# Full fused layer in raw Bass: gated linear-recurrence mixer, layer norm, top-2 expert routing, block-wise expert FFN and final layer norm, pipelined over four 2048-token chunks

A Trainium2 kernel in raw Bass, reviewed for correctness before it was run.

## The reference

~~~python
import numpy as np
import jax
import jax.numpy as jnp
def _softmax(x, axis=-1):
    return jax.nn.softmax(x, axis=axis)
def _gelu(x):
    return jax.nn.gelu(x, approximate=True)
def _silu(x):
    return jax.nn.silu(x)
def _sigmoid(x):
    return jax.nn.sigmoid(x)
def _layernorm(x, axis=-1, eps=1e-05):
    m = jnp.mean(x, axis=axis, keepdims=True)
    v = jnp.var(x, axis=axis, keepdims=True)
    return (x - m) / jnp.sqrt(v + eps)
def _scatter_add(tgt, idx, src, axis=0):
    return tgt.at[idx].add(src)
def _segment_sum(src, seg, n):
    return jax.ops.segment_sum(src, seg, n)
kernel_name = 'mk_seq_postln_d1_jaxref_r8_dfd1be'
def setup_inputs(seed: int=0):
    np.random.seed(seed)
    _w = jnp.asarray
    def _L0_attn_setup():
        import jax, jax.numpy as jnp
        import numpy as np
        EPS = 1e-06
        def _rmsnorm(x, w):
            ms = jnp.mean(jnp.square(x), axis=-1, keepdims=True)
            return x * jax.lax.rsqrt(ms + EPS) * w
        key = jax.random.key(seed)
        k1, k2, k3 = jax.random.split(key, 3)
        B, T, D = (4, 512, 128)
        d_inner = D
        x = jax.random.normal(k1, (B, T, D), dtype=jnp.float32)
        w_norm = jnp.ones((D,), dtype=jnp.float32)
        W_in = jax.random.normal(k2, (D, 3 * d_inner), dtype=jnp.float32) / np.sqrt(D)
        lambda_log = jnp.full((d_inner,), -0.5, dtype=jnp.float32)
        W_out = jax.random.normal(k3, (d_inner, D), dtype=jnp.float32) / np.sqrt(d_inner)
        return {'x': x, 'w_norm': w_norm, 'W_in': W_in, 'lambda_log': lambda_log, 'W_out': W_out}
    _L0_attn_in = _L0_attn_setup()
    def _L0_ffn_setup():
        import jax, jax.numpy as jnp
        import numpy as np
        HIDDEN = 128
        INTER = 256
        NUM_EXPERTS = 8
        TOPK = 2
        STD = 0.02
        key = jax.random.key(seed)
        k1, k2, k3, k4 = jax.random.split(key, 4)
        return {'hidden_states': jax.random.normal(k1, (1, 256, HIDDEN), dtype=jnp.float32), 'w1': jax.random.normal(k2, (NUM_EXPERTS, 2 * INTER, HIDDEN), dtype=jnp.float32) * STD, 'w2': jax.random.normal(k3, (NUM_EXPERTS, HIDDEN, INTER), dtype=jnp.float32) * STD, 'router_w': jax.random.normal(k4, (NUM_EXPERTS, HIDDEN), dtype=jnp.float32) * STD}
    _L0_ffn_in = _L0_ffn_setup()
    _d = {'L0_attn_x': _L0_attn_in['x'], 'L0_attn_w_norm': _L0_attn_in['w_norm'], 'L0_attn_W_in': _L0_attn_in['W_in'], 'L0_attn_lambda_log': _L0_attn_in['lambda_log'], 'L0_attn_W_out': _L0_attn_in['W_out'], 'L0_ffn_w1': _L0_ffn_in['w1'], 'L0_ffn_w2': _L0_ffn_in['w2'], 'L0_ffn_router_w': _L0_ffn_in['router_w']}
    _x0 = _d['L0_attn_x']
    _d['L0_attn_x'] = jax.random.normal(jax.random.fold_in(jax.random.key(seed), 1), (8, 1024, 128), dtype=_x0.dtype)
    del _x0
    return _d
def reference(L0_attn_x, L0_attn_w_norm, L0_attn_W_in, L0_attn_lambda_log, L0_attn_W_out, L0_ffn_w1, L0_ffn_w2, L0_ffn_router_w):
    def _L0_attn_ref(x, w_norm, W_in, lambda_log, W_out):
        import jax, jax.numpy as jnp
        import numpy as np
        EPS = 1e-06
        def _rmsnorm(x, w):
            ms = jnp.mean(jnp.square(x), axis=-1, keepdims=True)
            return x * jax.lax.rsqrt(ms + EPS) * w
        B, T, D = x.shape
        residual = x
        x_norm = _rmsnorm(x, w_norm)
        proj = jnp.einsum('btd,de->bte', x_norm, W_in)
        gate_a, gate_r, v = jnp.split(proj, 3, axis=-1)
        a = jax.nn.sigmoid(gate_a)
        r = jax.nn.sigmoid(gate_r)
        v = jax.nn.gelu(v, approximate=False)
        lam = jax.nn.sigmoid(lambda_log)
        u = (1.0 - a) * (r * v) * lam
        a_t = jnp.swapaxes(a, 0, 1)
        u_t = jnp.swapaxes(u, 0, 1)
        def step(h, au):
            at, ut = au
            h = at * h + ut
            return (h, h)
        h0 = jnp.zeros((B, a.shape[-1]), dtype=x.dtype)
        _, ys = jax.lax.scan(step, h0, (a_t, u_t))
        y = jnp.swapaxes(ys, 0, 1)
        return residual + jnp.einsum('bte,ed->btd', y, W_out)
    def _L0_ffn_ref(hidden_states, w1, w2, router_w):
        import jax, jax.numpy as jnp
        import numpy as np
        HIDDEN = 128
        INTER = 256
        NUM_EXPERTS = 8
        TOPK = 2
        STD = 0.02
        orig_shape = hidden_states.shape
        dtype = hidden_states.dtype
        x = hidden_states.reshape(-1, orig_shape[-1])
        E = w1.shape[0]
        gating = x @ router_w.T
        probs = jax.nn.softmax(gating.astype(jnp.float32), axis=-1)
        topk_w, sel = jax.lax.top_k(probs, TOPK)
        topk_w = topk_w.astype(dtype)
        combine = (jax.nn.one_hot(sel, E, dtype=dtype) * topk_w[..., None]).sum(axis=1)
        h = jnp.einsum('td,eid->tei', x, w1)
        gate = jax.nn.silu(h[..., :INTER])
        y = h[..., INTER:] * gate
        out = jnp.einsum('tei,ehi,te->th', y, w2, combine)
        return out.reshape(orig_shape)
    x = L0_attn_x
    x = _layernorm(x + _L0_attn_ref(x, L0_attn_w_norm, L0_attn_W_in, L0_attn_lambda_log, L0_attn_W_out), axis=-1)
    x = _layernorm(x + _L0_ffn_ref(x, L0_ffn_w1, L0_ffn_w2, L0_ffn_router_w), axis=-1)
    return x
_drawn_inputs = setup_inputs
def setup_inputs(seed=0):
    import zlib
    import numpy as np
    out = dict(_drawn_inputs(seed))
    spreads = {'L0_attn_w_norm': (1.0, 0.6), 'L0_attn_lambda_log': (-0.5, 0.6)}
    factors = {'L0_ffn_w1': 8.0, 'L0_ffn_w2': 8.0, 'L0_ffn_router_w': 8.0}
    for name, (base, spread) in spreads.items():
        noise = np.random.default_rng([zlib.crc32(name.encode()), seed]).standard_normal(out[name].shape)
        drawn = base * np.exp(spread * noise) if base else spread * noise
        out[name] = jnp.asarray(drawn.astype(out[name].dtype))
    for name, factor in factors.items():
        out[name] = (out[name] * factor).astype(out[name].dtype)
    return out
~~~

## The kernel

A first version; none has passed the check yet.

The kernel computes the whole layer over 8192 tokens in four chunks, with hand-placed semaphores on five engines. Each chunk is mixed, normalised and routed. Its tokens are then sorted by expert into 128-row blocks through indirect DMA, run through the experts in a four-stage software pipeline, gathered back, weighted and normalised. The mixer and router of chunk c+1 run before the experts of chunk c, and the combine of a chunk is put off by one more expert phase so that its gathers are hidden. Buffers that live across these phases are rotated by chunk number.

~~~python
import concourse.bass as bass
from concourse import mybir
from contextlib import ExitStack
F32 = mybir.dt.float32
BF16 = mybir.dt.bfloat16
I32 = mybir.dt.int32
ALU = mybir.AluOpType
ACT = mybir.ActivationFunctionType
AX = mybir.AxisListType
P = 128
D = 128
E = 8
INTER = 256
TOKENS = 8 * 1024
CHUNK = 2048
CHUNKS = TOKENS // CHUNK
TILES = CHUNK // P
GROUP = 512
GROUPS = CHUNK // GROUP
TPG = GROUP // P
SEQ_GROUPS = 1024 // GROUP
MAX_BLOCKS = 2 * TILES + E
RING = 4
RMS_EPS = 1e-6
LN_EPS = 1e-5
LOWEST = -3.0e38
RSQRT_MAGIC = float(0x5F3759DF)
def moe_layer(nc, x, w_norm, w_in, lambda_log, w_out, w1, w2, router_w, out):
    x_rows = x.rearrange("b t d -> (b t) d")
    out_rows = out.rearrange("b t d -> (b t) d")
    def chunk_view(rows, c):
        return rows[c * CHUNK:(c + 1) * CHUNK, :].rearrange("(g p j) d -> p g (j d)", p=P, j=TPG)
    def group_view(rows, c, g):
        r0 = c * CHUNK + g * GROUP
        return rows[r0:r0 + GROUP, :].rearrange("(p j) d -> p (j d)", j=TPG)
    x1_dram = [nc.dram_tensor(f"x1_rows_{c}", [CHUNK, D], F32, kind="Internal").ap() for c in range(CHUNKS)]
    slot_dram = [nc.dram_tensor(f"slot_rows_{c}", [MAX_BLOCKS * P, D], F32, kind="Internal").ap()
                 for c in range(CHUNKS)]
    with ExitStack() as ctx:
        def sb(name, shape, dt=F32):
            return ctx.enter_context(nc.sbuf_tensor(name, shape, dt))
        def bank(name):
            return ctx.enter_context(nc.psum_tensor(name, [P, 512], F32))
        def sem(name):
            return ctx.enter_context(nc.semaphore(name))
        w_in_raw = sb("w_in_raw", [P, 3 * D])
        w_in_sb = sb("w_in_sb", [P, 3 * D])
        w_out_sb = sb("w_out_sb", [P, D])
        w_norm_sb = sb("w_norm_sb", [P, 1])
        lam_log = sb("lam_log", [P, 1])
        lam = sb("lam", [P, 1])
        w_out_raw = sb("w_out_raw", [P, D])
        router_t = sb("router_t", [P, E])
        w1_raw = sb("w1_raw", [P, E * 4, P])
        w2_raw = sb("w2_raw", [P, E * 2, P])
        w1_t = sb("w1_t", [P, E * 2 * INTER])
        w2_t = sb("w2_t", [P, 2, E * D])
        ident = sb("ident", [P, P])
        before = sb("before", [P, P], BF16)
        ones = sb("ones", [P, P], BF16)
        lane_iota = sb("lane_iota", [P, P], BF16)
        block_iota = sb("block_iota", [P, 3, MAX_BLOCKS], BF16)
        token_parts = sb("token_parts", [P, TILES, 3, MAX_BLOCKS], BF16)
        first_key = sb("first_key", [P, TILES, E])
        block_no = sb("block_no", [P, MAX_BLOCKS, E])
        x_in = sb("x_in", [P, 2, TILES, D])
        square_junk = sb("square_junk", [P, TILES, D])
        sumsq = sb("sumsq", [P, TILES])
        rms_inv = sb("rms_inv", [P, TILES])
        nr_half = sb("nr_half", [P, TILES])
        nr_tmp = sb("nr_tmp", [P, TILES])
        nr_int = sb("nr_int", [P, TILES], I32)
        x_norm = sb("x_norm", [P, 2, GROUP])
        x_norm_t = sb("x_norm_t", [P, 2, GROUP])
        tanh_a = sb("tanh_a", [P, 2, GROUP])
        tanh_r = sb("tanh_r", [P, 2, GROUP])
        gelu_v = sb("gelu_v", [P, 2, GROUP])
        gate_a = sb("gate_a", [P, GROUP])
        u1 = sb("u1", [P, GROUP])
        u2 = sb("u2", [P, GROUP])
        state = sb("state", [P, 2, GROUP])
        z = sb("z", [P, TILES, D])
        stats = sb("stats", [P, TILES, 6])
        mean = sb("mean", [P, TILES])
        mean_diff = sb("mean_diff", [P, TILES])
        var = sb("var", [P, TILES])
        rstd = sb("rstd", [P, TILES])
        neg_mean_rstd = sb("neg_mean_rstd", [P, TILES])
        x1 = [sb(f"x1_{k}", [P, TILES, D]) for k in range(3)]
        x1_t = sb("x1_t", [P, 2, GROUP])
        logits = sb("logits", [P, TILES, E])
        top1 = sb("top1", [P, TILES])
        top2 = sb("top2", [P, TILES])
        top_gap = [sb(f"top_gap_{k}", [P, TILES]) for k in range(2)]
        route_a = sb("route_a", [P, TILES, E])
        route_b = sb("route_b", [P, TILES])
        pick = sb("pick", [P, 2, TILES, E])
        picked = sb("picked", [P, TILES + 1, E], BF16)
        shifted = [sb(f"shifted_{k}", [P, TILES, E]) for k in range(2)]
        exp_logits = [sb(f"exp_logits_{k}", [P, TILES, E]) for k in range(2)]
        exp_gap = [sb(f"exp_gap_{k}", [P, TILES]) for k in range(2)]
        weight = sb("weight", [P, 2, TILES])
        count_i = sb("count_i", [P, E], I32)
        blocks_of = sb("blocks_of", [P, E])
        block_end = sb("block_end", [P, E])
        slot_base = sb("slot_base", [P, E])
        one_row = sb("one_row", [P, E])
        slot_f = sb("slot_f", [P, 2, TILES])
        slot_i = [sb(f"slot_i_{k}", [P, 2, TILES], I32) for k in range(3)]
        part_i = sb("part_i", [P, 2, 2 * TILES], I32)
        slot_block = sb("slot_block", [P, 2 * TILES])
        slot_lane = sb("slot_lane", [P, 2 * TILES])
        ended = sb("ended", [P, MAX_BLOCKS, E])
        expert_f = sb("expert_f", [P, MAX_BLOCKS])
        w1_at = [sb(f"w1_at_{k}", [P, MAX_BLOCKS], I32) for k in range(2)]
        w2_at = [sb(f"w2_at_{k}", [P, MAX_BLOCKS], I32) for k in range(2)]
        lane_hot = sb("lane_hot", [P, 2, P], BF16)
        block_hot = sb("block_hot", [P, 2, 3, MAX_BLOCKS], BF16)
        token_pj = sb("token_pj", [P, MAX_BLOCKS])
        token_ps = sb("token_ps", [P, 3, MAX_BLOCKS])
        token_of = [sb(f"token_of_{k}", [P, MAX_BLOCKS], I32) for k in range(2)]
        xg = [sb(f"xg_{k}", [P, D]) for k in range(RING)]
        xg_t = sb("xg_t", [P, 2, P])
        silu = sb("silu", [P, 2, INTER])
        y = sb("y", [P, 2, INTER])
        y_t = sb("y_t", [P, 2, INTER])
        rows_out = sb("rows_out", [P, RING, D])
        og = sb("og", [P, 2, TILES, D])
        s = sb("s", [P, TILES, D])
        half_s = sb("half_s", [P, 2, D])
        fin = sb("fin", [P, TILES, D])
        ps_t = bank("ps_t")
        ps_a = bank("ps_a")
        ps_r = bank("ps_r")
        ps_v = bank("ps_v")
        ps_o = bank("ps_o")
        ps_y = bank("ps_y")
        ps_u = bank("ps_u")
        ps_q = bank("ps_q")
        ps_h = [ps_a, ps_r]
        ps_x = ps_v
        ps_logits = ps_q[:, 0:TILES * E].rearrange("p (i e) -> p i e", e=E)
        ps_rank = ps_q[:, 0:(TILES + 1) * E].rearrange("p (i e) -> p i e", e=E)
        ps_token = ps_q[:, 0:3 * MAX_BLOCKS].rearrange("p (a b) -> p a b", a=3)
        w_ready = sem("w_ready")
        experts_in = sem("experts_in")
        consts_ready = sem("consts_ready")
        consts_step = sem("consts_step")
        lam_ready = sem("lam_ready")
        x_loaded = [sem(f"x_loaded_{k}") for k in range(2)]
        sumsq_ready = sem("sumsq_ready")
        xn_ready = sem("xn_ready")
        xn_turned = sem("xn_turned")
        xn_t_ready = sem("xn_t_ready")
        proj_ready = sem("proj_ready")
        gates_ready = sem("gates_ready")
        state_ready = sem("state_ready")
        mixed = sem("mixed")
        z_ready = sem("z_ready")
        x1_ready = sem("x1_ready")
        x1_stored = [sem(f"x1_stored_{c}") for c in range(CHUNKS)]
        x1_turned = sem("x1_turned")
        x1_t_ready = sem("x1_t_ready")
        logits_done = sem("logits_done")
        shifted_ready = sem("shifted_ready")
        exps_ready = sem("exps_ready")
        picked_ready = sem("picked_ready")
        rank_ready = sem("rank_ready")
        experts_known = sem("experts_known")
        hot_ready = sem("hot_ready")
        hot_used = sem("hot_used")
        token_sum = sem("token_sum")
        tokens_known = sem("tokens_known")
        w_turned = sem("w_turned")
        w_t_ready = sem("w_t_ready")
        xg_ready = [sem(f"xg_ready_{k}") for k in range(RING)]
        xg_turned = sem("xg_turned")
        xg_t_ready = sem("xg_t_ready")
        h_ready = sem("h_ready")
        silu_ready = sem("silu_ready")
        y_ready = sem("y_ready")
        y_turned = sem("y_turned")
        y_t_ready = sem("y_t_ready")
        u_ready = sem("u_ready")
        rows_ready = sem("rows_ready")
        rows_stored = [sem(f"rows_stored_{k}") for k in range(RING)]
        og_ready = [sem(f"og_ready_{g}") for g in range(GROUPS)]
        s_done = sem("s_done")
        fin_ready = sem("fin_ready")
        out_stored = [sem(f"out_stored_{c}") for c in range(CHUNKS)]
        dve_step = sem("dve_step")
        block = ctx.enter_context(nc.Block())
        @block.sync
        def _(sp):
            def load_x(c):
                if c >= 2:
                    sp.wait_ge(z_ready, GROUPS * (c - 1))
                sp.dma_start(x_in[:, c % 2, :, :].rearrange("p (g j) d -> p g (j d)", j=TPG),
                             chunk_view(x_rows, c)).then_inc(x_loaded[c % 2], 16)
            def store_x1(c):
                for g in range(GROUPS):
                    sp.wait_ge(x1_ready, GROUPS * c + g + 1)
                    sp.dma_start(group_view(x1_dram[c], 0, g),
                                 x1[c % 3][:, g * TPG:(g + 1) * TPG, :].rearrange("p j d -> p (j d)")
                                 ).then_inc(x1_stored[c], 16)
            def store_block(c, b, k):
                sp.wait_ge(rows_ready, MAX_BLOCKS * c + b + 1)
                sp.dma_start(slot_dram[c][bass.ds(b * P, P), :], rows_out[:, k, :]).then_inc(rows_stored[k], 16)
            def store_out(c):
                for g in range(GROUPS):
                    sp.wait_ge(fin_ready, GROUPS * c + g + 1)
                    sp.dma_start(group_view(out_rows, c, g),
                                 fin[:, g * TPG:(g + 1) * TPG, :].rearrange("p j d -> p (j d)")
                                 ).then_inc(out_stored[c], 16)
            def store_blocks(c):
                with sp.Fori(0, MAX_BLOCKS // RING) as q:
                    for k in range(RING):
                        store_block(c, q * RING + k, k)
            load_x(0)
            with nc.allow_non_contiguous_dma(reason="the router's 1024 weights, once"):
                sp.dma_start(router_t[:], router_w.rearrange("e d -> d e")).then_inc(w_ready, 16)
            sp.dma_start(w_in_raw[:], w_in).then_inc(w_ready, 16)
            sp.dma_start(w_norm_sb[:], w_norm.rearrange("(d o) -> d o", o=1)).then_inc(w_ready, 16)
            sp.dma_start(lam_log[:], lambda_log.rearrange("(d o) -> d o", o=1)).then_inc(w_ready, 16)
            sp.dma_start(w_out_raw[:], w_out).then_inc(w_ready, 16)
            load_x(1)
            sp.dma_start(w1_raw[:], w1.rearrange("e (k p) d -> p (e k) d", p=P)).then_inc(experts_in, 16)
            sp.dma_start(w2_raw[:].rearrange("p (e k) i -> p e (k i)", k=2), w2.rearrange("e p i -> p e i")).then_inc(experts_in, 16)
            store_x1(0)
            for c in range(CHUNKS):
                if c + 2 < CHUNKS:
                    load_x(c + 2)
                if c + 1 < CHUNKS:
                    store_x1(c + 1)
                store_blocks(c)
                if c >= 1:
                    store_out(c - 1)
            store_out(CHUNKS - 1)
            for c in range(CHUNKS):
                sp.wait_ge(out_stored[c], 16 * GROUPS)
        @block.gpsimd
        def _(gp):
            nc.gpsimd.memset(ident[:], 0.0).then_inc(consts_step, 1)
            nc.gpsimd.memset(before[:], 1.0).then_inc(consts_step, 1)
            gp.wait_ge(consts_step, 2)
            nc.gpsimd.affine_select(out=ident[:], in_=ident[:], compare_op=ALU.not_equal, fill=1.0, base=0,
                                    pattern=[[-1, P]], channel_multiplier=1).then_inc(consts_ready, 1)
            nc.gpsimd.affine_select(out=before[:], in_=before[:], compare_op=ALU.is_gt, fill=0.0, base=0,
                                    pattern=[[1, P]], channel_multiplier=-1).then_inc(consts_ready, 1)
            nc.gpsimd.memset(ones[:], 1.0).then_inc(consts_ready, 1)
            nc.gpsimd.memset(one_row[:], 1.0).then_inc(consts_ready, 1)
            nc.gpsimd.memset(picked[:], 0.0).then_inc(consts_ready, 1)
            small = dict(allow_small_or_imprecise_dtypes=True)
            nc.gpsimd.iota(lane_iota[:], pattern=[[1, P]], base=0, channel_multiplier=0, **small).then_inc(consts_ready, 1)
            nc.gpsimd.iota(block_iota[:], pattern=[[0, 3], [1, MAX_BLOCKS]], base=0, channel_multiplier=0,
                           **small).then_inc(consts_ready, 1)
            nc.gpsimd.iota(token_parts[:, :, 0, :], pattern=[[0, TILES], [0, MAX_BLOCKS]], base=0,
                           channel_multiplier=1, **small).then_inc(consts_ready, 1)
            for i in range(TILES):
                for part, value in ((1, i % TPG), (2, i // TPG)):
                    nc.gpsimd.memset(token_parts[:, i, part, :], float(value)).then_inc(consts_ready, 1)
            nc.gpsimd.iota(first_key[:], pattern=[[0, TILES], [-1, E]], base=E, channel_multiplier=0,
                           **small).then_inc(consts_ready, 1)
            nc.gpsimd.iota(block_no[:], pattern=[[1, MAX_BLOCKS], [0, E]], base=0, channel_multiplier=0,
                           **small).then_inc(consts_ready, 1)
            def gather_blocks(c):
                gp.wait_ge(x1_stored[c], 16 * GROUPS)
                gp.wait_ge(tokens_known, c + 1)
                for b in range(MAX_BLOCKS):
                    n = MAX_BLOCKS * c + b
                    if n >= RING:
                        gp.wait_ge(xg_turned, n - RING + 1)
                    gp.indirect_dma_start(xg[b % RING][:], None, x1_dram[c],
                                          bass.IndirectOffsetOnAxis(ap=token_of[c % 2][:, b:b + 1], axis=0)
                                          ).then_inc(xg_ready[b % RING], 16)
            def gather_combine(c):
                for k in range(RING):
                    gp.wait_ge(rows_stored[k], 16 * (MAX_BLOCKS // RING) * (c + 1))
                for i in range(TILES):
                    if c >= 1 and i % TPG == 0:
                        gp.wait_ge(s_done, GROUPS * (c - 1) + i // TPG + 1)
                    for k in range(2):
                        gp.indirect_dma_start(og[:, k, i, :], None, slot_dram[c],
                                              bass.IndirectOffsetOnAxis(ap=slot_i[c % 3][:, k, i:i + 1], axis=0)
                                              ).then_inc(og_ready[i // TPG], 16)
            for c in range(CHUNKS):
                gather_blocks(c)
                gather_combine(c)
        CONSTS = 10 + 2 * TILES
        @block.tensor
        def _(pe):
            pe.wait_ge(consts_ready, CONSTS)
            pe.wait_ge(w_ready, 16 * 5)
            def turn_x(c, g):
                n = GROUPS * c + g
                pe.wait_ge(xn_ready, n + 1)
                if n >= 1:
                    pe.wait_ge(xn_t_ready, n)
                if g == 0 and c >= 1:
                    pe.wait_ge(x1_t_ready, GROUPS * c)
                    pe.wait_ge(w_t_ready, 12)
                t = ps_t[:].rearrange("p (q j) -> p j q", j=TPG)
                for j in range(TPG):
                    last = nc.tensor.transpose(t[:, j, :], x_norm[:, n % 2, j * D:(j + 1) * D], ident[:])
                last.then_inc(xn_turned, 1)
            def project(c, g):
                n = GROUPS * c + g
                pe.wait_ge(xn_t_ready, n + 1)
                if n >= 1:
                    pe.wait_ge(gates_ready, 3 * n)
                for k, ps in enumerate((ps_a, ps_r, ps_v)):
                    nc.tensor.matmul(ps[:], w_in_sb[:, k * D:(k + 1) * D], x_norm_t[:, n % 2, :],
                                     start=True, stop=True).then_inc(proj_ready, 1)
            def mix(c, g):
                n = GROUPS * c + g
                pe.wait_ge(state_ready, n + 1)
                if n >= 1:
                    pe.wait_ge(z_ready, n)
                st = state[:, n % 2, :].rearrange("p (q j) -> p j q", j=TPG)
                for j in range(TPG):
                    last = nc.tensor.matmul(ps_o[:, j * D:(j + 1) * D], st[:, j, :], w_out_sb[:],
                                            start=True, stop=True)
                last.then_inc(mixed, 1)
            def router(c):
                for g in range(GROUPS):
                    n = GROUPS * c + g
                    pe.wait_ge(x1_ready, n + 1)
                    if g == 0:
                        pe.wait_ge(xn_t_ready, GROUPS * (c + 1))
                    else:
                        pe.wait_ge(x1_t_ready, n)
                    for j in range(TPG):
                        last = nc.tensor.transpose(ps_t[:, j * P:(j + 1) * P], x1[c % 3][:, g * TPG + j, :], ident[:])
                    last.then_inc(x1_turned, 1)
                    pe.wait_ge(x1_t_ready, n + 1)
                    if g == 0 and c >= 1:
                        pe.wait_ge(tokens_known, c)
                    for j in range(TPG):
                        last = nc.tensor.matmul(ps_logits[:, g * TPG + j, :], x1_t[:, n % 2, j * P:(j + 1) * P],
                                                router_t[:], start=True, stop=True)
                    last.then_inc(logits_done, 1)
            def rank(c):
                pe.wait_ge(picked_ready, c + 1)
                nc.tensor.matmul(ps_rank[:], before[:], picked[:], start=True, stop=False)
                for i in range(TILES):
                    rest = TILES - i
                    last = nc.tensor.matmul(ps_rank[:, i + 1:, :], ones[:],
                                            picked[:, i:i + 1, :].to_broadcast([P, rest, E]),
                                            start=False, stop=(i == TILES - 1))
                last.then_inc(rank_ready, 1)
            def slot_tokens(c):
                for m in range(2 * TILES):
                    pe.wait_ge(hot_ready, 2 * TILES * c + m + 1)
                    last = nc.tensor.matmul(ps_token[:], lane_hot[:, m % 2, :], block_hot[:, m % 2, :, :],
                                            start=(m == 0), stop=(m == 2 * TILES - 1))
                    last.then_inc(hot_used, 1)
            def mixer(c):
                turn_x(c, 0)
                project(c, 0)
                turn_x(c, 1)
                for g in range(GROUPS):
                    if g + 1 < GROUPS:
                        project(c, g + 1)
                    if g + 2 < GROUPS:
                        turn_x(c, g + 2)
                    mix(c, g)
                router(c)
                rank(c)
                slot_tokens(c)
            def turn_weights():
                pe.wait_ge(experts_in, 32)
                pe.wait_ge(x1_t_ready, GROUPS)
                for q in range(12):
                    if q >= 1:
                        pe.wait_ge(w_t_ready, q)
                    for j in range(4):
                        m = 4 * q + j
                        raw = w1_raw[:, m, :] if m < 4 * E else w2_raw[:, m - 4 * E, :]
                        last = nc.tensor.transpose(ps_t[:, j * P:(j + 1) * P], raw, ident[:])
                    last.then_inc(w_turned, 1)
            def turn_rows(c, b, k):
                pe.wait_ge(xg_ready[k], (b - k + (MAX_BLOCKS * c + RING)) * (16 // RING))
                n = b + MAX_BLOCKS * c
                if not (isinstance(b, int) and n == 0):
                    pe.wait_ge(xg_t_ready, n)
                nc.tensor.transpose(ps_x[:, 0:P], xg[k][:], ident[:]).then_inc(xg_turned, 1)
            def up(c, b, k):
                n = b + MAX_BLOCKS * c
                pe.wait_ge(xg_t_ready, n + 1)
                if not (isinstance(n, int) and n < 2):
                    pe.wait_ge(y_ready, n - 1)
                at = pe.value_load(w1_at[c % 2][0:1, bass.ds(b, 1)], min_val=0, max_val=(E - 1) * 2 * INTER)
                nc.tensor.matmul(ps_h[k % 2][:], xg_t[:, k % 2, :], w1_t[:, bass.ds(at, 2 * INTER)],
                                 start=True, stop=True).then_inc(h_ready, 1)
            def turn_y(c, b, k):
                n = b + MAX_BLOCKS * c
                pe.wait_ge(y_ready, n + 1)
                if not (isinstance(n, int) and n < 1):
                    pe.wait_ge(y_t_ready, n)
                for j in range(2):
                    last = nc.tensor.transpose(ps_y[:, j * P:(j + 1) * P], y[:, k % 2, j * P:(j + 1) * P], ident[:])
                last.then_inc(y_turned, 1)
            def down(c, b, k):
                n = b + MAX_BLOCKS * c
                pe.wait_ge(y_t_ready, n + 1)
                if not (isinstance(n, int) and n < 1):
                    pe.wait_ge(rows_ready, n)
                at = pe.value_load(w2_at[c % 2][0:1, bass.ds(b, 1)], min_val=0, max_val=(E - 1) * D)
                for j in range(2):
                    last = nc.tensor.matmul(ps_u[:, 0:D], y_t[:, k % 2, j * P:(j + 1) * P],
                                            w2_t[:, j, bass.ds(at, D)], start=(j == 0), stop=(j == 1))
                last.then_inc(u_ready, 1)
            def step(c, t, k, lo=0, hi=MAX_BLOCKS):
                for lag, work in enumerate((turn_rows, up, turn_y, down)):
                    if isinstance(t, int) and not 0 <= t - lag < MAX_BLOCKS:
                        continue
                    work(c, t - lag, (k - lag) % RING)
            def experts(c):
                pe.wait_ge(experts_known, c + 1)
                for t in range(RING):
                    step(c, t, t)
                with pe.Fori(1, MAX_BLOCKS // RING) as q:
                    for k in range(RING):
                        step(c, q * RING + k, k)
                for t in range(MAX_BLOCKS, MAX_BLOCKS + 3):
                    step(c, t, t % RING)
            mixer(0)
            turn_weights()
            for c in range(CHUNKS):
                if c + 1 < CHUNKS:
                    mixer(c + 1)
                if c == 0:
                    pe.wait_ge(w_t_ready, 12)
                experts(c)
        @block.scalar
        def _(act):
            act.wait_ge(w_ready, 16 * 5)
            nc.scalar.activation(lam[:], lam_log[:], ACT.Sigmoid).then_inc(lam_ready, 1)
            def squares(c):
                act.wait_ge(x_loaded[c % 2], 16 * (c // 2 + 1))
                if c >= 1:
                    act.wait_ge(xn_ready, GROUPS * (c - 1) + 1)
                for i in range(TILES):
                    last = nc.scalar.activation(square_junk[:, i, :], x_in[:, c % 2, i, :], ACT.Square,
                                                accum_out=sumsq[:, i:i + 1])
                last.then_inc(sumsq_ready, 1)
            def copy_xn(c, g):
                n = GROUPS * c + g
                act.wait_ge(xn_turned, n + 1)
                if n >= 2:
                    act.wait_ge(proj_ready, 3 * (n - 1))
                nc.scalar.copy(x_norm_t[:, n % 2, :], ps_t[:]).then_inc(xn_t_ready, 1)
            def gates(c, g):
                n = GROUPS * c + g
                if n >= 2:
                    act.wait_ge(state_ready, n - 1)
                act.wait_ge(proj_ready, 3 * n + 1)
                nc.scalar.activation(tanh_a[:, n % 2, :], ps_a[:], ACT.Tanh, scale=0.5).then_inc(gates_ready, 1)
                act.wait_ge(proj_ready, 3 * n + 2)
                nc.scalar.activation(tanh_r[:, n % 2, :], ps_r[:], ACT.Tanh, scale=0.5).then_inc(gates_ready, 1)
                act.wait_ge(proj_ready, 3 * n + 3)
                nc.scalar.activation(gelu_v[:, n % 2, :], ps_v[:], ACT.Gelu).then_inc(gates_ready, 1)
            def mixer(c):
                squares(c)
                copy_xn(c, 0)
                copy_xn(c, 1)
                for g in range(GROUPS):
                    gates(c, g)
                    if g + 2 < GROUPS:
                        copy_xn(c, g + 2)
                for g in range(GROUPS):
                    n = GROUPS * c + g
                    act.wait_ge(x1_turned, n + 1)
                    if n >= 2:
                        act.wait_ge(logits_done, n - 1)
                    nc.scalar.copy(x1_t[:, n % 2, :], ps_t[:]).then_inc(x1_t_ready, 1)
            def exps(c):
                act.wait_ge(shifted_ready, c + 1)
                nc.scalar.activation(exp_logits[c % 2][:], shifted[c % 2][:], ACT.Exp)
                nc.scalar.activation(exp_gap[c % 2][:], top_gap[c % 2][:], ACT.Exp).then_inc(exps_ready, 1)
            def copy_weights():
                w1_v = w1_t[:].rearrange("p (q n) -> p q n", n=512)
                w2_v = w2_t[:].rearrange("p k (e h) -> p e k h", h=D)
                for q in range(12):
                    act.wait_ge(w_turned, q + 1)
                    if q < 8:
                        dst, src = w1_v[:, q, :], ps_t[:]
                    else:
                        m = 2 * (q - 8)
                        dst = w2_v[:, m:m + 2, :, :]
                        src = ps_t[:].rearrange("p (e k h) -> p e k h", e=2, k=2)
                    nc.scalar.copy(dst, src).then_inc(w_t_ready, 1)
            def copy_rows(c, b, k):
                n = b + MAX_BLOCKS * c
                act.wait_ge(xg_turned, n + 1)
                if not (isinstance(n, int) and n < 2):
                    act.wait_ge(h_ready, n - 1)
                nc.scalar.copy(xg_t[:, k % 2, :], ps_x[:, 0:P]).then_inc(xg_t_ready, 1)
            def gate(c, b, k):
                n = b + MAX_BLOCKS * c
                act.wait_ge(h_ready, n + 1)
                if not (isinstance(n, int) and n < 2):
                    act.wait_ge(y_ready, n - 1)
                nc.scalar.activation(silu[:, k % 2, :], ps_h[k % 2][:, 0:INTER], ACT.Silu).then_inc(silu_ready, 1)
            def copy_out(c, b, k):
                n = b + MAX_BLOCKS * c
                act.wait_ge(u_ready, n + 1)
                if not (isinstance(n, int) and n < RING):
                    act.wait_ge(rows_stored[k], (b - k + MAX_BLOCKS * c) * (16 // RING))
                nc.scalar.copy(rows_out[:, k, :], ps_u[:, 0:D]).then_inc(rows_ready, 1)
            def step(c, t, k):
                for lag, work in ((0, copy_rows), (1, gate), (3, copy_out)):
                    if isinstance(t, int) and not 0 <= t - lag < MAX_BLOCKS:
                        continue
                    work(c, t - lag, (k - lag) % RING)
            def experts(c):
                for t in range(RING):
                    step(c, t, t)
                with act.Fori(1, MAX_BLOCKS // RING) as q:
                    for k in range(RING):
                        step(c, q * RING + k, k)
                for t in range(MAX_BLOCKS, MAX_BLOCKS + 3):
                    step(c, t, t % RING)
            mixer(0)
            exps(0)
            copy_weights()
            for c in range(CHUNKS):
                if c + 1 < CHUNKS:
                    mixer(c + 1)
                    exps(c + 1)
                experts(c)
        @block.vector
        def _(dve):
            steps = [0]
            def mark(ins):
                ins.then_inc(dve_step, 1)
                steps[0] += 1
            def after_marks():
                dve.wait_ge(dve_step, steps[0])
            def link(ins):
                mark(ins)
                after_marks()
            def inverse_root(dst, src, eps, scale):
                link(nc.vector.tensor_scalar(nr_half[:], src, scale, eps, ALU.mult, ALU.add))
                link(nc.vector.tensor_scalar(nr_int[:], nr_half[:].bitcast(I32), 1, None, ALU.arith_shift_right))
                link(nc.vector.tensor_scalar(dst.bitcast(I32), nr_int[:], -1.0, RSQRT_MAGIC, ALU.mult, ALU.add))
                link(nc.vector.tensor_scalar(nr_half[:], nr_half[:], -0.5, None, ALU.mult))
                for _ in range(3):
                    link(nc.vector.tensor_tensor(nr_tmp[:], dst, dst, ALU.mult))
                    link(nc.vector.tensor_tensor(nr_tmp[:], nr_tmp[:], nr_half[:], ALU.mult))
                    link(nc.vector.scalar_tensor_tensor(dst, nr_tmp[:], 1.5, dst, ALU.add, ALU.mult))
            def layer_stats():
                mark(nc.vector.tensor_tensor(mean[:], stats[:, :, 1], stats[:, :, 4], ALU.add))
                mark(nc.vector.tensor_tensor(mean_diff[:], stats[:, :, 1], stats[:, :, 4], ALU.subtract))
                mark(nc.vector.tensor_tensor(var[:], stats[:, :, 2], stats[:, :, 5], ALU.add))
                after_marks()
                link(nc.vector.tensor_tensor(mean_diff[:], mean_diff[:], mean_diff[:], ALU.mult))
                link(nc.vector.scalar_tensor_tensor(var[:], mean_diff[:], D / 4.0, var[:], ALU.mult, ALU.add))
                inverse_root(rstd[:], var[:], LN_EPS, 1.0 / D)
                link(nc.vector.scalar_tensor_tensor(neg_mean_rstd[:], mean[:], -0.5, rstd[:], ALU.mult, ALU.mult))
            def normalise(c, g):
                n = GROUPS * c + g
                if n >= 2:
                    dve.wait_ge(xn_turned, n - 1)
                tiles = slice(g * TPG, (g + 1) * TPG)
                nc.vector.tensor_tensor(x_norm[:, n % 2, :].rearrange("p (j d) -> p j d", j=TPG),
                                        x_in[:, c % 2, tiles, :],
                                        rms_inv[:, tiles].rearrange("p (j o) -> p j o", o=1).to_broadcast([P, TPG, D]),
                                        ALU.mult).then_inc(xn_ready, 1)
            def recur(c, g):
                n = GROUPS * c + g
                if n >= 2:
                    dve.wait_ge(mixed, n - 1)
                dve.wait_ge(gates_ready, 3 * n + 1)
                mark(nc.vector.tensor_scalar(gate_a[:], tanh_a[:, n % 2, :], 0.5, 0.5, ALU.mult, ALU.add))
                dve.wait_ge(gates_ready, 3 * n + 3)
                link(nc.vector.scalar_tensor_tensor(u1[:], tanh_a[:, n % 2, :], -1.0, gelu_v[:, n % 2, :],
                                                    ALU.add, ALU.mult))
                link(nc.vector.scalar_tensor_tensor(u2[:], tanh_r[:, n % 2, :], 1.0, u1[:], ALU.add, ALU.mult))
                first = 0.0 if g % SEQ_GROUPS == 0 else state[:, (n - 1) % 2, GROUP - 1:GROUP]
                if g % SEQ_GROUPS:
                    dve.wait_ge(state_ready, n)
                nc.vector.tensor_tensor_scan(state[:, n % 2, :], gate_a[:], u2[:], first, ALU.mult, ALU.add
                                             ).then_inc(state_ready, 1)
            def residual(c, g):
                n = GROUPS * c + g
                dve.wait_ge(mixed, n + 1)
                tiles = slice(g * TPG, (g + 1) * TPG)
                nc.vector.scalar_tensor_tensor(z[:, tiles, :].rearrange("p j d -> p (j d)"),
                                               x_in[:, c % 2, tiles, :].rearrange("p j d -> p (j d)"), 2.0,
                                               ps_o[:], ALU.mult, ALU.add).then_inc(z_ready, 1)
                dve.wait_ge(z_ready, n + 1)
                for i in range(g * TPG, (g + 1) * TPG):
                    mark(nc.vector.bn_stats(stats[:, i, :], z[:, i, :]))
            def mixer(c):
                dve.wait_ge(sumsq_ready, c + 1)
                inverse_root(rms_inv[:], sumsq[:], RMS_EPS, 1.0 / D)
                normalise(c, 0)
                normalise(c, 1)
                for g in range(GROUPS):
                    recur(c, g)
                    if g + 2 < GROUPS:
                        normalise(c, g + 2)
                    residual(c, g)
                after_marks()
                layer_stats()
                if c >= 3:
                    dve.wait_ge(x1_stored[c - 3], 16 * GROUPS)
                for g in range(GROUPS):
                    for i in range(g * TPG, (g + 1) * TPG):
                        last = nc.vector.tensor_scalar(x1[c % 3][:, i, :], z[:, i, :], rstd[:, i:i + 1],
                                                       neg_mean_rstd[:, i:i + 1], ALU.mult, ALU.add)
                    last.then_inc(x1_ready, 1)
            def over_experts(v):
                return v.rearrange("p (i o) -> p i o", o=1).to_broadcast([P, TILES, E])
            def pick_top(k, values, top):
                link(nc.vector.tensor_reduce(top, values, AX.X, ALU.max))
                link(nc.vector.tensor_tensor(route_a[:], values, over_experts(top), ALU.is_equal))
                link(nc.vector.tensor_tensor(route_a[:], route_a[:], first_key[:], ALU.mult))
                link(nc.vector.tensor_reduce(route_b[:], route_a[:], AX.X, ALU.max))
                link(nc.vector.tensor_tensor(pick[:, k], first_key[:], over_experts(route_b[:]), ALU.is_equal))
            def route(c):
                dve.wait_ge(logits_done, GROUPS * (c + 1))
                link(nc.vector.tensor_copy(logits[:], ps_logits[:]))
                pick_top(0, logits[:], top1[:])
                mark(nc.vector.tensor_tensor(shifted[c % 2][:], logits[:], over_experts(top1[:]), ALU.subtract))
                after_marks()
                link(nc.vector.scalar_tensor_tensor(logits[:], pick[:, 0], LOWEST, logits[:], ALU.mult, ALU.add))
                pick_top(1, logits[:], top2[:])
                nc.vector.tensor_tensor(picked[:, 0:TILES, :], pick[:, 0], pick[:, 1], ALU.add
                                        ).then_inc(picked_ready, 1)
                nc.vector.tensor_tensor(top_gap[c % 2][:], top2[:], top1[:], ALU.subtract).then_inc(shifted_ready, 1)
                dve.wait_ge(rank_ready, c + 1)
                link(nc.vector.tensor_scalar(count_i[:], ps_rank[:, TILES, :], float(P - 1), None, ALU.add))
                link(nc.vector.tensor_scalar(count_i[:], count_i[:], 7, None, ALU.arith_shift_right))
                link(nc.vector.tensor_copy(blocks_of[:], count_i[:]))
                link(nc.vector.tensor_tensor_scan(block_end[:], one_row[:], blocks_of[:], 0.0, ALU.mult, ALU.add))
                link(nc.vector.tensor_tensor(slot_base[:], block_end[:], blocks_of[:], ALU.subtract))
                link(nc.vector.tensor_scalar(slot_base[:], slot_base[:], float(P), None, ALU.mult))
                link(nc.vector.tensor_tensor(route_a[:], ps_rank[:, 0:TILES, :],
                                             slot_base[:].rearrange("p (o e) -> p o e", o=1).to_broadcast([P, TILES, E]),
                                             ALU.add))
                for k in range(2):
                    link(nc.vector.tensor_tensor(pick[:, k], pick[:, k], route_a[:], ALU.mult))
                    link(nc.vector.tensor_reduce(slot_f[:, k], pick[:, k], AX.X, ALU.add))
                slots = slot_i[c % 3]
                link(nc.vector.tensor_copy(slots[:], slot_f[:]))
                flat = slots[:].rearrange("p k i -> p (k i)")
                mark(nc.vector.tensor_scalar(part_i[:, 0], flat, 7, None, ALU.arith_shift_right))
                mark(nc.vector.tensor_scalar(part_i[:, 1], flat, P - 1, None, ALU.bitwise_and))
                after_marks()
                mark(nc.vector.tensor_copy(slot_block[:], part_i[:, 0]))
                mark(nc.vector.tensor_copy(slot_lane[:], part_i[:, 1]))
                after_marks()
                link(nc.vector.tensor_tensor(ended[:], block_no[:],
                                             block_end[:].rearrange("p (o e) -> p o e", o=1)
                                             .to_broadcast([P, MAX_BLOCKS, E]), ALU.is_ge))
                link(nc.vector.tensor_reduce(expert_f[:], ended[:], AX.X, ALU.add))
                link(nc.vector.tensor_scalar(expert_f[:], expert_f[:], float(E - 1), None, ALU.min))
                nc.vector.tensor_scalar(w1_at[c % 2][:], expert_f[:], float(2 * INTER), None, ALU.mult)
                nc.vector.tensor_scalar(w2_at[c % 2][:], expert_f[:], float(D), None, ALU.mult
                                        ).then_inc(experts_known, 1)
                for m in range(2 * TILES):
                    n = 2 * TILES * c + m
                    if n >= 2:
                        dve.wait_ge(hot_used, n - 1)
                    nc.vector.tensor_scalar(lane_hot[:, m % 2, :], lane_iota[:], slot_lane[:, m:m + 1], None,
                                            ALU.is_equal)
                    nc.vector.scalar_tensor_tensor(block_hot[:, m % 2].rearrange("p a b -> p (a b)"),
                                                   block_iota[:].rearrange("p a b -> p (a b)"),
                                                   slot_block[:, m:m + 1],
                                                   token_parts[:, m % TILES].rearrange("p a b -> p (a b)"),
                                                   ALU.is_equal, ALU.mult).then_inc(hot_ready, 1)
                dve.wait_ge(hot_used, 2 * TILES * (c + 1))
                link(nc.vector.tensor_copy(token_ps[:], ps_token[:]))
                link(nc.vector.scalar_tensor_tensor(token_pj[:], token_ps[:, 0], float(TPG), token_ps[:, 1],
                                                    ALU.mult, ALU.add))
                if c >= 2:
                    for k in range(RING):
                        dve.wait_ge(xg_ready[k], 16 * (MAX_BLOCKS // RING) * (c - 1))
                nc.vector.scalar_tensor_tensor(token_of[c % 2][:], token_ps[:, 2], float(GROUP), token_pj[:],
                                               ALU.mult, ALU.add).then_inc(tokens_known, 1)
            def product(c, b, k):
                n = b + MAX_BLOCKS * c
                dve.wait_ge(silu_ready, n + 1)
                if not (isinstance(n, int) and n < 2):
                    dve.wait_ge(y_turned, n - 1)
                nc.vector.tensor_tensor(y[:, k % 2, :], silu[:, k % 2, :], ps_h[k % 2][:, INTER:2 * INTER],
                                        ALU.mult).then_inc(y_ready, 1)
            def copy_y(c, b, k):
                n = b + MAX_BLOCKS * c
                dve.wait_ge(y_turned, n + 1)
                if not (isinstance(n, int) and n < 2):
                    dve.wait_ge(u_ready, n - 1)
                nc.vector.tensor_copy(y_t[:, k % 2, :], ps_y[:, 0:INTER]).then_inc(y_t_ready, 1)
            def step(c, t, k):
                for lag, work in ((2, copy_y), (1, product)):
                    if isinstance(t, int) and not 0 <= t - lag < MAX_BLOCKS:
                        continue
                    work(c, t - lag, (k - lag) % RING)
            def experts(c):
                for t in range(RING):
                    step(c, t, t)
                with dve.Fori(1, MAX_BLOCKS // RING) as q:
                    for k in range(RING):
                        step(c, q * RING + k, k)
                for t in range(MAX_BLOCKS, MAX_BLOCKS + 3):
                    step(c, t, t % RING)
            def combine(c):
                dve.wait_ge(exps_ready, c + 1)
                link(nc.vector.tensor_reduce(route_b[:], exp_logits[c % 2][:], AX.X, ALU.add))
                link(nc.vector.reciprocal(weight[:, 0], route_b[:]))
                link(nc.vector.tensor_tensor(weight[:, 1], weight[:, 0], exp_gap[c % 2][:], ALU.mult))
                for g in range(GROUPS):
                    dve.wait_ge(og_ready[g], 16 * 2 * TPG * (c + 1))
                    for i in range(g * TPG, (g + 1) * TPG):
                        mark(nc.vector.scalar_tensor_tensor(s[:, i, :], og[:, 0, i, :], weight[:, 0, i:i + 1],
                                                            x1[c % 3][:, i, :], ALU.mult, ALU.add))
                    after_marks()
                    for i in range(g * TPG, (g + 1) * TPG):
                        last = nc.vector.scalar_tensor_tensor(s[:, i, :], og[:, 1, i, :], weight[:, 1, i:i + 1],
                                                              s[:, i, :], ALU.mult, ALU.add)
                    last.then_inc(s_done, 1)
                    dve.wait_ge(s_done, GROUPS * c + g + 1)
                    for i in range(g * TPG, (g + 1) * TPG):
                        mark(nc.vector.bn_stats(stats[:, i, :], s[:, i, :]))
                after_marks()
                layer_stats()
                if c >= 1:
                    dve.wait_ge(out_stored[c - 1], 16 * GROUPS)
                for g in range(GROUPS):
                    for i in range(g * TPG, (g + 1) * TPG):
                        last = nc.vector.tensor_scalar(fin[:, i, :], s[:, i, :], rstd[:, i:i + 1],
                                                       neg_mean_rstd[:, i:i + 1], ALU.mult, ALU.add)
                    last.then_inc(fin_ready, 1)
            dve.wait_ge(w_ready, 16 * 5)
            dve.wait_ge(consts_ready, CONSTS)
            dve.wait_ge(lam_ready, 1)
            mark(nc.vector.tensor_scalar(w_in_sb[:], w_in_raw[:], w_norm_sb[:], None, ALU.mult))
            mark(nc.vector.tensor_scalar(w_out_sb[:], w_out_raw[:], lam[:], -0.25, ALU.mult, ALU.mult))
            after_marks()
            mixer(0)
            route(0)
            for c in range(CHUNKS):
                if c + 1 < CHUNKS:
                    mixer(c + 1)
                    route(c + 1)
                experts(c)
                if c >= 1:
                    combine(c - 1)
            combine(CHUNKS - 1)
_INS = ["L0_attn_x", "L0_attn_w_norm", "L0_attn_W_in", "L0_attn_lambda_log", "L0_attn_W_out",
        "L0_ffn_w1", "L0_ffn_w2", "L0_ffn_router_w"]
def kernel(**inputs):
    import numpy as _np
    import concourse.bacc as _bacc
    from concourse import mybir as _mybir
    from concourse.bass_utils import run_bass_kernel_spmd as _run
    nc = _bacc.Bacc("TRN2", target_bir_lowering=False, num_devices=1)
    arrays, args = {}, []
    for name in _INS:
        a = _np.ascontiguousarray(inputs[name])
        arrays[f"in_{name}"] = a
        args.append(nc.dram_tensor(f"in_{name}", a.shape, _mybir.dt.from_np(a.dtype), kind="ExternalInput").ap())
    out = nc.dram_tensor("out", (8, 1024, 128), _mybir.dt.from_np(_np.dtype("float32")), kind="ExternalOutput").ap()
    moe_layer(nc, *args, out)
    r = _run(nc, [arrays], core_ids=[0])
    return r.results[0]["out"]
~~~

## The check

The check is the build for the chip, then a run in the instruction-level simulator with its race detector on. The run must end, and the outputs must be finite and agree with the reference within bounds. The ways it can end:

A. it passes
B. a data race: two accesses to the same memory (SBUF, PSUM or DRAM) that nothing orders, a PSUM bank conflict among them
C. a semaphore race: a wait that different increments can meet, or an increment or clear that is not ordered with a wait and can change what the wait sees
D. deadlock or hang: instructions wait on each other for ever, whether the build finds the cycle, the simulator stops, or the run times out
E. NaN or inf turns up in an output or on the way
F. wrong values: finite, but they differ from the reference by more than the check allows
G. a read of memory that was never written or still holds another tile's data, or an access out of bounds
H. the build refuses the kernel: no space, an operand or instruction that the hardware rules do not allow, or a check of the builder such as low-precision accumulation
I. the chip stops the program with an error

## The review, before the run

**Least trusted: values kept from routing until `combine`.** The order on VectorE is:
- `mixer(0) route(0)`
- `mixer(1) route(1) experts(0)`
- `mixer(2) route(2) experts(1) combine(0)`
- `mixer(3) route(3) experts(2) combine(1)`
- `experts(3) combine(2)`, then `combine(3)`

So `combine(c)` runs after `route(c+2)`, and anything kept from routing to combine needs three copies. `x1` and `slot_i` have three and use `c % 3`. `exp_logits` and `exp_gap` have two and use `c % 2`.

ScalarE runs `mixer(2)`, `exps(2)`, `experts(1)`. `exps(2)` waits only on `shifted_ready` and writes `exp_logits[0]` and `exp_gap[0]`. Nothing makes it wait for `combine(0)`, and no such wait could be added in this order without a cycle. `combine(0)` needs `experts(1)` on VectorE, whose `product` waits on `silu_ready`, which ScalarE raises only after `exps(2)`.

`dve.wait_ge(exps_ready, c + 1)` asks for 1, but the count is already 3. `combine(0)` therefore builds `weight` from chunk 2, and `combine(1)` from chunk 3. Chunks 2 and 3 come out right.

The overwrite is ordered before the read through ScalarE program order and `silu_ready`. It is deterministic, so the race detector has nothing to report. All values are initialised and finite.

Size of the error: router weights are about 0.16, so logits spread by about 1.8 and the top probabilities vary widely by token. The FFN output is at least comparable to `x1`, so other tokens' weights shift half the output far beyond rounding.

**Other rotations, found safe**
- `shifted`, `top_gap`: `route(c+2)` follows a `sumsq_ready` wait that ScalarE meets after `exps(c)`.
- `token_of`: guarded by `xg_ready[k] >= 160*(c-1)`, exactly ten gathers per slot per chunk.
- `w1_at`, `w2_at`: `route(c+2)` waits on `logits_done` from PE work after `experts(c)`.
- `x1`: reuse waits on `x1_stored[c-3]` and follows `combine(c-3)`.
- `og`: guarded by `s_done`. `fin`: guarded by `out_stored[c-1]`.
- `x_in`: reloaded after `z_ready >= 4*(c-1)`.

**PSUM, eight banks, all used**
- `ps_t`: each refill waits on `xn_t_ready`, `x1_t_ready` or `w_t_ready`.
- `ps_q`: logits, rank and token sums are separated by `tokens_known`, `picked_ready`, `rank_ready` and `hot_ready`.
- `ps_a`, `ps_r`, `ps_v` pass between mixer and experts. PE has by then waited on every `y_ready` and `xg_t_ready`, and in the other direction on `state_ready`.
- `product` follows `silu_ready`, so ScalarE and VectorE do not read one bank together.
- Rank: the first matmul covers all 136 columns, and the later ones accumulate inside them.

**Counts**
- `consts_ready` is 10 + 32 = 42, equal to `CONSTS`.
- `w_ready` is 80, `experts_in` 32, `og_ready[g]` 128 per chunk, and `rows_stored[k]` 160 per chunk.
- For b = 4q + k the `xg_ready` threshold is 16(q + 10c + 1), which is correct.
- Each ring semaphore has one DMA in flight.

**Deadlock.** Each pipeline stage at step t depends on work of step t−1 or earlier, or on an earlier stage of step t. Sync issues `store_x1(c+1)` before `store_blocks(c)`, matching PE order. No cycle found.

**Layout and indexing.** Token = 512g + 4p + j in load, scan, store and `token_of`. Blocks cannot exceed 40. Empty slots gather row 0. The `w1` and `w2` transposes match their dynamic slices.

**Numerics.** `bn_stats` merging with D/4 is right. Three Newton steps absorb the rounded magic constant. The −0.25·λ factor folded into `w_out_sb` matches the gates. bf16 one-hots and indices are exact below 256.

**Same-engine reads on VectorE.** Dependent pairs go through `link`, `after_marks` or a dedicated semaphore wait.

**Space.** About 209,000 bytes per partition against about 212,800. This is tight but fits.

Chances: A 2%, B 4%, C 2%, D 2%, E 1%, F 82%, G 2%, H 5%, I 0%.

Forecast: F.

## The result

The version gave wrong values.

~~~text
output 0 (8, 1024, 128): relative error 2.228e-01 (under 2e-2 is asked for); farthest at (2, 616, 51): 0.7141138911247253 for -2.2464065551757812
~~~

## The repair

A later version passed the same check. Against the failing version:

~~~diff
--- before.py
+++ after.py
@@ -97,8 +97,8 @@
         pick = sb("pick", [P, 2, TILES, E])
         picked = sb("picked", [P, TILES + 1, E], BF16)
         shifted = [sb(f"shifted_{k}", [P, TILES, E]) for k in range(2)]
-        exp_logits = [sb(f"exp_logits_{k}", [P, TILES, E]) for k in range(2)]
-        exp_gap = [sb(f"exp_gap_{k}", [P, TILES]) for k in range(2)]
+        exp_logits = [sb(f"exp_logits_{k}", [P, TILES, E]) for k in range(3)]
+        exp_gap = [sb(f"exp_gap_{k}", [P, TILES]) for k in range(3)]
         weight = sb("weight", [P, 2, TILES])
         count_i = sb("count_i", [P, E], I32)
         blocks_of = sb("blocks_of", [P, E])
@@ -476,8 +476,8 @@
                     nc.scalar.copy(x1_t[:, n % 2, :], ps_t[:]).then_inc(x1_t_ready, 1)
             def exps(c):
                 act.wait_ge(shifted_ready, c + 1)
-                nc.scalar.activation(exp_logits[c % 2][:], shifted[c % 2][:], ACT.Exp)
-                nc.scalar.activation(exp_gap[c % 2][:], top_gap[c % 2][:], ACT.Exp).then_inc(exps_ready, 1)
+                nc.scalar.activation(exp_logits[c % 3][:], shifted[c % 2][:], ACT.Exp)
+                nc.scalar.activation(exp_gap[c % 3][:], top_gap[c % 2][:], ACT.Exp).then_inc(exps_ready, 1)
             def copy_weights():
                 w1_v = w1_t[:].rearrange("p (q n) -> p q n", n=512)
                 w2_v = w2_t[:].rearrange("p k (e h) -> p e k h", h=D)
@@ -708,9 +708,9 @@
                     step(c, t, t % RING)
             def combine(c):
                 dve.wait_ge(exps_ready, c + 1)
-                link(nc.vector.tensor_reduce(route_b[:], exp_logits[c % 2][:], AX.X, ALU.add))
+                link(nc.vector.tensor_reduce(route_b[:], exp_logits[c % 3][:], AX.X, ALU.add))
                 link(nc.vector.reciprocal(weight[:, 0], route_b[:]))
-                link(nc.vector.tensor_tensor(weight[:, 1], weight[:, 0], exp_gap[c % 2][:], ALU.mult))
+                link(nc.vector.tensor_tensor(weight[:, 1], weight[:, 0], exp_gap[c % 3][:], ALU.mult))
                 for g in range(GROUPS):
                     dve.wait_ge(og_ready[g], 16 * 2 * TPG * (c + 1))
                     for i in range(g * TPG, (g + 1) * TPG):
~~~

## Which parts matter

Each of these was run through the same check:

- only the part of the repair at lines 100 to 101 (from `exp_logits = [sb(f"exp_logits_{k}", [P, TILES, E]) for k in range(2)]`) of the failing version: gave wrong values, as before
- only the part of the repair at lines 479 to 480 (from `nc.scalar.activation(exp_logits[c % 2][:], shifted[c % 2][:], ACT.Exp)`) of the failing version: was refused by the build ("IndexError: list index out of range /   line 766, in kernel: moe_layer(nc, *args, out) /   line 435, in moe_layer: @block.scalar")
- only the part of the repair at lines 711 to 713 (from `link(nc.vector.tensor_reduce(route_b[:], exp_logits[c % 2][:], AX.X, A`) of the failing version: was refused by the build ("IndexError: list index out of range /   line 766, in kernel: moe_layer(nc, *args, out) /   line 532, in moe_layer: @block.vector")
- the repair without its part at lines 100 to 101 (from `exp_logits = [sb(f"exp_logits_{k}", [P, TILES, E]) for k in range(2)]`) of the failing version: was refused by the build ("IndexError: list index out of range /   line 766, in kernel: moe_layer(nc, *args, out) /   line 435, in moe_layer: @block.scalar")
- the repair without its part at lines 479 to 480 (from `nc.scalar.activation(exp_logits[c % 2][:], shifted[c % 2][:], ACT.Exp)`) of the failing version: read memory that it had not written, or went out of bounds ("RuntimeError: Attempt to read data for sbuf tensor exp_logits_2 (id: 66) accessed memory that's uninitialized")
- the repair without its part at lines 711 to 713 (from `link(nc.vector.tensor_reduce(route_b[:], exp_logits[c % 2][:], AX.X, A`) of the failing version: gave wrong values ("output 0 (8, 1024, 128): relative error 2.216e-01 (under 2e-2 is asked for); farthest at (7, 337, 61): -0.279598206281662 for -3.0445353984832764")

## Why

**The fault.** The exponentials for the routing weights stay live longer than their two buffers allow. The lines are `exp_logits = [sb(f"exp_logits_{k}", [P, TILES, E]) for k in range(2)]`, the matching `exp_gap` line, the writes in `exps(c)` and the reads in `combine(c)`, all indexed by `c % 2`.

In code order, ScalarE runs:

- `mixer(0)`, `exps(0)`, `copy_weights()`
- trip c = 0: `mixer(1)`, `exps(1)`, `experts(0)`
- trip c = 1: `mixer(2)`, `exps(2)`, `experts(1)`
- trip c = 2: `mixer(3)`, `exps(3)`, `experts(2)`
- trip c = 3: `experts(3)`

VectorE runs `combine(0)` at the end of trip 1, after `experts(1)`. It runs `combine(1)` at the end of trip 2, `combine(2)` at the end of trip 3, and `combine(3)` last.

`product` inside VectorE's `experts(1)` waits on `silu_ready`. ScalarE raises that count from its own `experts(1)`, which stands after `exps(2)`. So `exps(2)` has always written slot 0 before `combine(0)` reads it. In the same way `exps(3)` has written slot 1 before `combine(1)` reads it.

The wait `dve.wait_ge(exps_ready, c + 1)` does not help. At `combine(0)` it asks for 1 and the count is already 3. It shows that `exps(0)` has happened, not that its data is still there.

Chunk 0 is therefore weighted with chunk 2's probabilities and chunk 1 with chunk 3's. Chunks 2 and 3 get their own. The expert rows, `slot_i` and `x1` are right, so the output is finite but wrong.

The tool reports `relative error 2.228e-01` with the farthest element at `(2, 616, 51)`. That is token 2 · 1024 + 616 = 2664, which lies in chunk 1, one of the two damaged chunks. Write and read are ordered through `silu_ready`, so this is not a race.

**The repair.** Three slots are live at once: when `combine(0)` runs, chunks 0, 1 and 2 have all been written. With `c % 3`, `exps(3)` is the first to reuse a slot, slot 0. It waits for `shifted_ready` to reach 4, which comes from `route(3)`, and `route(3)` follows `combine(0)` on VectorE. No further wait is needed.

The repair cures the fault: it removes the overwrite of data still to be read and touches no check. `shifted` and `top_gap` rightly stay at two copies, because only `exps` reads them later, well before the slot is refilled.

**The runs of parts.** All three parts are needed, and no line of the repair is unrelated.

- Allocation alone gave wrong values as before, since the third buffers are never indexed.
- Either index change without the allocation was refused with `list index out of range`.
- Without the change in `exps`, slot 2 is never written. `combine(2)` reads it, and the tool names `exp_logits_2` as uninitialized.
- Without the change in `combine`, `combine(2)` reads slot 0, which holds chunk 3, and `combine(3)` reads slot 1, which holds chunk 1. The farthest element moves to `(7, 337, 61)`, token 7505, in chunk 3. The damage has moved from chunks 0 and 1 to chunks 2 and 3, as the slot arithmetic says.

**Not settled.** The tool prints one worst element, so the per-chunk split is read from the code and not printed. The size 2.228e-01 was not derived.

## On a chip

It would do the same harm on a chip: the overwrite follows from the order of the code and from `silu_ready`, so the first two chunks would get other tokens' weights without any error raised. This rests on the code, and on the Trainium skill's page "TensorE: Matmul & The Clock Gate", which states that the ScalarE and VectorE queues are strictly first-in first-out; a chip run was not run.

## The review in hindsight

The review was right in both cause and letter. The deciding step was to write out VectorE's loop phase by phase and conclude that "`combine(c)` runs after `route(c+2)`". It then compared the copies of each buffer kept from routing to combine: `x1` and `slot_i` have three, `exp_logits` and `exp_gap` two.

It also separated a race from a stale value. It found the chain through `silu_ready` that orders the overwrite before the read, and noted that a wait for 1 against a count of 3 protects nothing. That is why F was chosen over B or C.

One weak point is the size of the error. "The FFN output is at least comparable to `x1`" was stated without working it out. The forecast needed only that the error exceed 2e-2, which the run confirmed.

## What to carry to other kernels

When a consumer phase is put off to hide latency, list every buffer that lives from the producer to that consumer and count the producer trips that can run from the one that fills it up to that consumer; while the order stays so, each needs at least that many copies and the same index at every writer and reader, and what holds back the next reuse of a slot must still be checked. Here two of the four SBUF buffers filled in the mixer or router and held for the combine had the right depth and two did not. A wait that a count has reached some value shows that the data was once written, not that it is still there. If the overwrite is itself ordered before the read, the outcome can be wrong values with no race reported.
